# A change to a kernel

A Trainium2 kernel in raw Bass. Each change is traced through the code before it is run; then its result is given, and at the end why.

## The inputs

From the reference program:

~~~python
kernel_name = 'mk_adj_ffn_d4_adj_r2_f04b1a'
~~~

The reference program's inputs, by name, type and shape:

~~~text
x: float32 [16, 512, 128]
adj: int32 [16, 512, 512]
L0_gnn_Wq: float32 [128, 128]
L0_gnn_bq: float32 [128]
L0_gnn_Wk: float32 [128, 128]
L0_gnn_bk: float32 [128]
L0_gnn_Wv: float32 [128, 128]
L0_gnn_bv: float32 [128]
L0_gnn_Wo: float32 [128, 128]
L0_gnn_bo: float32 [128]
L0_ffn_W_ih: float32 [512, 128]
L0_ffn_W_hh: float32 [512, 128]
L0_ffn_b_ih: float32 [512]
L0_ffn_b_hh: float32 [512]
L0_ffn_W_lin: float32 [2, 128]
L0_ffn_b_lin: float32 [2]
L0_ffn_fw_att: float32 [1, 128]
L0_ffn_bw_att: float32 [1, 128]
L1_gnn_Wqkv: float32 [384, 128]
L1_gnn_bqkv: float32 [384]
L1_gnn_Wo: float32 [128, 128]
L1_gnn_bo: float32 [128]
L1_gnn_ln1_g: float32 [128]
L1_gnn_ln1_b: float32 [128]
L1_gnn_W1: float32 [512, 128]
L1_gnn_b1: float32 [512]
L1_gnn_W2: float32 [128, 512]
L1_gnn_b2: float32 [128]
L1_gnn_ln2_g: float32 [128]
L1_gnn_ln2_b: float32 [128]
L1_ffn_attention_mask: float32 [8, 1, 1, 2048]
L1_ffn_wr: float32 [128, 1]
L1_ffn_br: float32 [1]
L1_ffn_w1: float32 [128, 512]
L1_ffn_b1: float32 [512]
L1_ffn_w2: float32 [512, 128]
L1_ffn_b2: float32 [128]
L2_gnn_W: float32 [128, 128]
L2_gnn_a: float32 [256]
L2_ffn_Wr: float32 [128, 8]
L2_ffn_br: float32 [8]
L2_ffn_ln_g: float32 [8, 128]
L2_ffn_ln_b: float32 [8, 128]
L2_ffn_W1: float32 [8, 128, 512]
L2_ffn_b1: float32 [8, 512]
L2_ffn_W2: float32 [8, 512, 128]
L2_ffn_b2: float32 [8, 128]
L3_gnn_W: float32 [128, 128]
L3_gnn_a: float32 [1, 256]
L3_ffn_ln1_w: float32 [128]
L3_ffn_ln2_w: float32 [128]
L3_ffn_wq: float32 [128, 128]
L3_ffn_wk: float32 [64, 128]
L3_ffn_wv: float32 [64, 128]
L3_ffn_wo: float32 [128, 128]
L3_ffn_router_w: float32 [8, 128]
L3_ffn_w1: float32 [8, 341, 128]
L3_ffn_w2: float32 [8, 128, 341]
L3_ffn_w3: float32 [8, 341, 128]
~~~

## The kernel

This version passes the check below. Parts that the changes do not touch are left out, as marked.

~~~python
from contextlib import ExitStack
import numpy as np
import concourse.bass as bass
from concourse import mybir
F32 = mybir.dt.float32
BF16 = mybir.dt.bfloat16
I32 = mybir.dt.int32
ALU = mybir.AluOpType
ACT = mybir.ActivationFunctionType
AX = mybir.AxisListType
P = 128
B = 16
N = 512
D = 128
T = N // P
BIG = 1e30
LN_EPS = 1e-5
class Mem:
    def __init__(self, nc, ctx, tag):
        self.nc, self.ctx, self.tag, self.sems = nc, ctx, tag, []
        ctx.callback(self.clear)
    def sb(self, name, shape, dt=F32):
        return self.ctx.enter_context(self.nc.sbuf_tensor(f"{self.tag}_{name}", shape, dt))
    def ps(self, name, shape=(P, 512), dt=F32):
        return self.ctx.enter_context(self.nc.psum_tensor(f"{self.tag}_{name}", list(shape), dt))
# ... lines 26 to 28 left out
    def clear(self):
        numbers = sorted(sem.num for sem in self.sems)
        first = min(numbers, default=0)
        for n, after in zip(numbers, numbers[1:] + [None]):
            if after != n + 1:
                self.nc.gpsimd.sem_clear(range(first, n + 1))
                first = after
        self.nc.all_engine_barrier()
class Chain:
    def __init__(self, engine, sem, base=0):
        self.engine, self.sem, self.base, self.n = engine, sem, base, 0
    def step(self, ins):
        ins.then_inc(self.sem, 1)
        self.n += 1
    def settle(self):
        self.engine.wait_ge(self.sem, self.base + self.n)
class Core:
    def __init__(self, nc, ctx, dram):
# ... lines 47 to 50 left out
        self.x_stat = m.sb("x_stat", [P, B, T, 2])
# ... lines 52 to 54 left out
        self.ident_bf = m.sb("ident_bf", [P, P], BF16)
        self.passed = {nc.vector.engine: m.sem("passed_dve"), nc.gpsimd.engine: m.sem("passed_pool")}
# ... lines 57 to 66 left out
def apart(engine, core):
    engine.sem_inc(core.passed[engine.engine], 1)
class Spare:
    def __init__(self, core, k):
        self.region, self.at = core.params[k % 2], SPAN[k][1] - SPAN[k][0]
    def sb(self, shape, dt=F32):
# ... lines 73 to 94 left out
def spans():
    place, span, at = {}, [], 0
# ... lines 97 to 106 left out
def row_stats(dve, chain, core, six, two, tile):
    for t in range(T):
        chain.step(dve.bn_stats(six[:, t, :], tile[:, t, :]))
    chain.settle()
    apart(dve, core)
    for t in range(T):
        chain.step(dve.bn_aggr(two[:, t, :], six[:, t, :]))
WRITE_STEPS = 2 * T + 3
def write_x(dve, chain, core, b, change, base, upd, six, two):
    chain.step(dve.tensor_tensor(upd[:, :, :], change, base, ALU.add))
    chain.settle()
    apart(dve, core)
    chain.step(dve.tensor_copy(core.x_res[:, b], upd[:, :, :]))
    row_stats(dve, chain, core, six, two, upd)
    chain.settle()
    apart(dve, core)
    chain.step(dve.tensor_copy(core.x_stat[:, b], two[:, :, :]))
    chain.settle()
def rsqrt_stats(pool, done, rstd, shift, stat, scratch, half, eps, rms=False):
    pool.memset(half, -0.5).then_inc(done, 1)
    if rms:
        pool.tensor_tensor(shift, stat[:, :, :, 0], stat[:, :, :, 0], ALU.mult).then_inc(done, 1)
# ... lines 129 to 140 left out
    pool.tensor_tensor(shift, stat[:, :, :, 0], rstd, ALU.mult).then_inc(done, 1)
    pool.wait_ge(done, 4)
    pool.tensor_scalar(shift, shift, -1.0, None, ALU.mult).then_inc(done, 1)
    pool.wait_ge(done, 5)
def over_features(ap):
    return ap.unsqueeze(2).broadcast_to([P, T, D])
def flat(ap):
    return ap.rearrange("p a b -> p (a b)")
def load_stage(core):
    nc = core.nc
    with ExitStack() as ctx:
        m = Mem(nc, ctx, "load")
        six = m.sb("six", [P, T, 6])
        two = m.sb("two", [P, T, 2])
        x_in = [m.sem(f"x_in{b}") for b in range(B)]
        ones_set, ident_set, bf_set, chain_sem = m.sem("ones_set"), m.sem("ident_set"), m.sem("bf_set"), m.sem("chain")
        block = ctx.enter_context(nc.Block())
# ... lines 158 to 164 left out
        def _(pool):
            pool.memset(core.ident[:, :], 0.0).then_inc(ones_set, 1)
            pool.wait_ge(ones_set, 1)
            pool.affine_select(out=core.ident[:, :], in_=core.ident[:, :], compare_op=ALU.not_equal, fill=1.0,
                               base=0, pattern=[[-1, P]], channel_multiplier=1).then_inc(ident_set, 1)
            pool.wait_ge(ident_set, 1)
            pool.tensor_copy(core.ident_bf[:, :], core.ident[:, :]).then_inc(bf_set, 1)
        @block.vector
        def _(dve):
            chain = Chain(dve, chain_sem)
            for b in range(B):
                dve.wait_ge(x_in[b], 16)
                row_stats(dve, chain, core, six, two, core.x_res[:, b])
# ... lines 178 to 183 stand in the diff
        m = Mem(nc, ctx, tag)
        items = 4 * T * groups
        rstd, shift = m.sb("rstd", [P, B, T]), m.sb("shift", [P, B, T])
        scratch, half = m.sb("scratch", [P, B, T]), m.sb("half", [P, B, T])
# ... lines 188 to 207 stand in the diff
        rinv = m.sb("rinv", [P, T, 4])
        ctx_tok = spare.sb([P, T, D])
        ctxT = spare.sb([P, N])
        upd = spare.sb([P, T, D])
        six, two = m.sb("six", [P, T, 6]), m.sb("two", [P, T, 2])
        misc = [m.ps(f"misc{i}") for i in range(2)]
        score = [m.ps(f"score{i}") for i in range(2)]
        tpose = [m.ps(f"tpose{i}") for i in range(2)]
        o_ps = [m.ps(f"o{g}") for g in range(2)]
# ... lines 217 to 225 stand in the diff
            cos, sin, ln1w = core.param(k, "cos"), core.param(k, "sin"), core.param(k, "ln1w")
        else:
            bq, bk, bv, bo = (core.param(k, w + tag[-1]) for w in ("bq", "bk", "bv", "bo"))
        block = ctx.enter_context(nc.Block())
        @block.sync
        def _(sp):
            core.load_params(sp, k + 1)
            if rope:
                return
            adj = core.dram["adj"].rearrange("b (t p) n -> b p t n", p=P)
            sp.dma_start(adj_raw[:, :, :], adj[0]).then_inc(S["adj_in"], 16)
            with sp.Fori(1, B) as b:
                sp.wait_ge(S["adj_free"], b)
                sp.dma_start(adj_raw[:, :, :], adj[b]).then_inc(S["adj_in"], 16)
        @block.gpsimd
        def _(pool):
# ... lines 242 to 257 stand in the diff
                pool.tensor_tensor(xn[s][:, :, :], xn[s][:, :, :], over_features(shift[:, b]), ALU.add)\
                    .then_inc(S["xn_ready"], 1)
                pool.wait_ge(S["adj_in"], 16 * (b + 1))
                apart(pool, core)
                if sym:
                    pool.tensor_scalar(mask[s][:, :, :], adj_raw[:, :, :], 0.0, None, ALU.is_gt)\
                        .then_inc(S["adj_free"], 1)
                else:
                    pool.tensor_scalar(mask[s][:, :, :], adj_raw[:, :, :], 0.0, BIG, ALU.is_equal, ALU.mult)\
                        .then_inc(S["adj_free"], 1)
            with pool.Fori(0, B // 2) as j:
                for s in range(2):
                    graph(j * 2 + s, s)
        @block.tensor
        def _(pe):
# ... lines 273 to 315 stand in the diff
                half_n = (items * b) // 2 if isinstance(b, int) else b * (items // 2)
                pe.wait_ge(S["probT_act"] if n % 2 == 0 else S["probT_dve"], half_n + n // 2 + 1)
                for u in range(keys(n // 4 % T)):
                    last = pe.transpose(tpose[n % 2][:, u * P:(u + 1) * P], prob[:, n % PR, u * P:(u + 1) * P],
                                        core.ident[:, :])
                last.then_inc(S["prob_free"], 1)
# ... lines 322 to 328 stand in the diff
                for u in range(T):
                    for j in range(4):
                        first = u * P if rope else 0
# ... lines 332 to 367 stand in the diff
            act.wait_ge(core.params_in[k], 16)
            if rope:
                act.mul(ncos[:, :], cos, -scale).then_inc(S["const_set"], 1)
                act.mul(nsin[:, :], sin, -scale).then_inc(S["const_set"], 1)
# ... lines 372 to 378 stand in the diff
                    act.wait_ge(S["pv_done"], groups * b + n // (4 * T) + 1)
                t, j = n // 4 % T, n % 4
# ... lines 381 to 423 stand in the diff
                    dve.memset(q[j][:, :], 0.0).then_inc(S["zeros_set"], 1)
            dve.memset(v32[:, :, :, :], 0.0).then_inc(S["rot_ready"], 1)
# ... lines 426 to 432 stand in the diff
                dve.memset(v32[:, :, :, head_dim:head_dim + 1], 1.0).then_inc(S["rot_ready"], 1)
            def copy_probT(b, n):
                dve.wait_ge(S["prob_free"], items * b + n + 1 + PR)
                if n % (4 * T) == 1:
                    dve.wait_ge(S["pv_done"], groups * b + n // (4 * T) + 1)
                t, j = n // 4 % T, n % 4
# ... lines 439 to 524 stand in the diff
    CB = C * B
    CHUNKS = N // C
    GATE = [0, 1, 3, 2]
    with ExitStack() as ctx:
        m = Mem(nc, ctx, "lstm")
        rstd, shift = m.sb("rstd", [P, B, T]), m.sb("shift", [P, B, T])
        scratch, half = m.sb("scratch", [P, B, T]), m.sb("half", [P, B, T])
        xn = [m.sb(f"xn{s}", [P, T, D]) for s in range(2)]
        xT = m.sb("xT", [P, N * B])
# ... lines 534 to 547 left out
        logit0, gated, sums, before, after = (m.sb(n, [P, N]) for n in ("logit0", "gated", "sums", "before", "after"))
        upd = m.sb("upd", [P, T, D])
        six, two = m.sb("six", [P, T, 6]), m.sb("two", [P, T, 2])
# ... lines 551 to 558 left out
        S = {n: m.sem(n) for n in names}
        par = lambda name: core.param(k, name)
        block = ctx.enter_context(nc.Block())
# ... lines 562 to 565 left out
        def _(pool):
            rsqrt_stats(pool, S["stat_done"], rstd[:, :, :], shift[:, :, :], core.x_stat, scratch[:, :, :],
                        half[:, :, :], LN_EPS)
            def normalise(b, s):
                pool.wait_ge(S["xt_in_psum"], b + 1)
                pool.tensor_tensor(xn[s][:, :, :], core.x_res[:, b], over_features(rstd[:, b]), ALU.mult)\
                    .then_inc(S["half_mean"], 1)
                pool.wait_ge(S["half_mean"], b + 1)
                pool.tensor_tensor(xn[s][:, :, :], xn[s][:, :, :], over_features(shift[:, b]), ALU.add)\
                    .then_inc(S["xn_ready"], 1)
            with pool.Fori(0, B // 2) as j:
                for s in range(2):
                    normalise(j * 2 + s, s)
# ... lines 579 to 582 left out
            pool.sem_inc(S["hist_saved"], 2)
            with pool.Fori(0, CHUNKS // 2) as it:
# ... lines 585 to 587 left out
        def _(pe):
            pe.sem_inc(S["xt_in_psum"], 2)
# ... lines 590 to 601 left out
            def project(c, n):
                pe.wait_ge(S["xg_ready"], 4 * c + n + 1)
                g = GATE[n]
                pe.matmul(xproj[n % 2][:, 0:CB], par("w_ih")[:, g * P:(g + 1) * P], xT[:, bass.ds(c * CB, CB)],
                          start=True, stop=True).then_inc(S["xproj_done"], 1)
# ... lines 607 to 611 left out
            def recur(step, t):
                for part, sem in enumerate(("hi_ready", "mid_ready", "lo_ready")):
# ... lines 614 to 643 left out
            def back(b):
                pe.wait_ge(S["out_ready"], b + 1)
                for t in range(T):
                    last = pe.transpose(tpose[0][:, t * P:(t + 1) * P], before[:, t * P:(t + 1) * P], core.ident[:, :])
                last.then_inc(S["out_in_psum"], 1)
# ... lines 649 to 653 left out
        def _(act):
            act.sem_inc(S["xT_act"], 1)
            act.sem_inc(S["xg_ready"], 2)
            act.wait_ge(core.params_in[k], 16)
            with act.Fori(0, B // 2) as j:
                act.wait_ge(S["xt_in_psum"], j * 2 + 1 + 2)
                act.copy(xT[:, :].rearrange("p (t b) -> p b t", b=B)[:, j * 2, :], tpose[0][:, :]).then_inc(S["xT_act"], 1)
# ... lines 661 to 665 left out
            def step(g, t):
                act.wait_ge(S["gates_done"], g + 1)
                bank = gates[t % 2]
                act.activation(sig[:, :, :], bank[:, 0:3 * B].rearrange("p (g b) -> p g b", b=B), ACT.Sigmoid)\
                    .then_inc(S["sig_ready"], 1)
                act.activation(gc[:, 0, :], bank[:, 3 * B:4 * B], ACT.Tanh).then_inc(S["tg_ready"], 1)
                act.wait_ge(S["c_ready"], g + 1)
                act.activation(tanh_c[:, :], gc[:, 1, :], ACT.Tanh).then_inc(S["tc_ready"], 1)
# ... lines 674 to 771 left out
def ffn1_stage(core, k):
    nc = core.nc
    H = 4
    with ExitStack() as ctx:
# ... lines 776 to 782 left out
        upd = m.sb("upd", [P, T, D])
        six, two = m.sb("six", [P, T, 6]), m.sb("two", [P, T, 2])
# ... lines 785 to 791 left out
        S = {n: m.sem(n) for n in names}
# ... lines 793 to 798 left out
        def _(pool):
# ... lines 800 to 803 left out
            def first(b, s):
# ... lines 805 to 854 left out
            def graph(b, s):
                act.wait_ge(S["y_in_psum"], b + 1)
                act.copy(yT[s][:, :], tp[s][:, :]).then_inc(S["yT_ready"], 1)
                for n in range(H):
                    act.wait_ge(S["hid_done"], H * b + n + 1)
                    act.activation(hid[s][:, n, :], hid_ps[n % 2][:, :], ACT.Relu, bias=par("f1b1")[:, n:n + 1])\
                        .then_inc(S["hid_free"], 1)
# ... lines 862 to 865 left out
        def _(dve):
# ... lines 867 to 869 left out
            def graph(b, s):
# ... lines 871 to 881 left out
                for t in range(T):
                    ins = dve.bn_aggr(rstat[s][:, t, :], six[:, t, :])
# ... lines 884 to 899 left out
class Rows:
    def __init__(self, m, core, S, source, shifted=True):
        self.core, self.S, self.source, self.shifted = core, S, source, shifted
# ... lines 903 to 908 left out
    def normalise(self, pool, b, s):
        S, xn = self.S, self.xn[s][:, :, :]
        pool.wait_ge(S["xn_free"], b + 1)
        if not self.shifted:
            pool.tensor_tensor(xn, self.source[:, b], over_features(self.rstd[:, b]), ALU.mult).then_inc(S["xn_ready"], 1)
            return
        pool.tensor_tensor(xn, self.source[:, b], over_features(self.rstd[:, b]), ALU.mult).then_inc(S["half_mean"], 1)
        pool.wait_ge(S["half_mean"], b + 1)
        pool.tensor_tensor(xn, xn, over_features(self.shift[:, b]), ALU.add).then_inc(S["xn_ready"], 1)
    NAMES = ["stat_done", "xn_free", "half_mean", "xn_ready"]
def pairs(engine, graph, first=0, last=B):
# ... lines 920 to 924 left out
        last = pe.transpose(bank[:, t * P:(t + 1) * P], tile[:, t, :], core.ident[:, :])
    return last
def mod_stage(core, k):
# ... lines 928 to 930 left out
    with ExitStack() as ctx:
# ... lines 932 to 934 left out
        S = {n: m.sem(n) for n in names}
        rows_ = Rows(m, core, S, core.x_res)
        xT = [m.sb(f"xT{s}", [P, N]) for s in range(2)]
# ... lines 938 to 945 left out
        upd = m.sb("upd", [P, T, D])
        six, two = m.sb("six", [P, T, 6]), m.sb("two", [P, T, 2])
# ... lines 948 to 987 left out
        def _(act):
            act.sem_inc(S["hid_free"], 2)
            act.wait_ge(core.params_in[k], 16)
            def graph(b, s):
                act.wait_ge(S["xt_done"], b + 1)
                act.copy(xT[s][:, :], tp[:, :]).then_inc(S["xT_ready"], 1)
                for n in range(H):
                    act.wait_ge(S["hid_done"], H * b + n + 1)
                    act.activation(hid[s][:, n, :], hid_ps[n % 2][:, :], ACT.Gelu_apprx_tanh,
                                   bias=par("mb1")[:, n:n + 1]).then_inc(S["hid_free"], 1)
# ... lines 998 to 1041 left out
        S = {n: m.sem(n) for n in names}
        rows_ = Rows(m, core, S, core.x_res)
        adj_raw = m.sb("adj_raw", [P, T, N], I32)
        mask = [m.sb(f"mask{s}", [P, T, N], BF16) for s in range(2)]
        xT = m.sb("xT", [P, N])
# ... lines 1047 to 1053 left out
        total, rinv = m.sb("total", [P, T]), m.sb("rinv", [P, T])
        probT = m.sb("probT", [P, T, T, P])
        y = m.sb("y", [P, T, D])
        upd = m.sb("upd", [P, T, D])
        six, two = m.sb("six", [P, T, 6]), m.sb("two", [P, T, 2])
        tp, h_ps, s_ps, t_ps, o_ps = (m.ps(n) for n in ("tp", "h_ps", "s_ps", "t_ps", "o_ps"))
# ... lines 1060 to 1075 left out
            def graph(b, s):
                rows_.normalise(pool, b, s)
                pool.wait_ge(S["adj_in"], 16 * (b + 1))
                pool.wait_ge(S["x_done"], b + 1)
                apart(pool, core)
                pool.tensor_scalar(mask[s][:, :, :], adj_raw[:, :, :], 0.0, -BIG, ALU.is_le if i == 2 else ALU.is_equal,
                                   ALU.mult).then_inc(S["adj_free"], 1)
# ... lines 1083 to 1086 left out
            pe.sem_inc(S["pv_done"], 1)
# ... lines 1088 to 1148 left out
            def copy_probT(b, t):
                act.wait_ge(S["prob_turned"], T * b + t + 1)
                if t == 0:
                    act.wait_ge(S["pv_done"], b + 1)
                act.copy(probT[:, t, :, :].rearrange("p u q -> p (u q)"), tpose[t % 2][:, :]).then_inc(S["probT_act"], 1)
# ... lines 1154 to 1203 left out
E_ = 8
TOP = 2
def prep_stage(core, k, kind):
# ... lines 1207 to 1209 left out
    R = B * T
# ... lines 1211 to 1214 left out
        S = {n: m.sem(n) for n in names}
        rows_ = Rows(m, core, S, core.x_res if renorm else core.mid, shifted=renorm)
        xT = [m.sb(f"xT{s}", [P, N]) for s in range(2)]
        six, two = m.sb("six", [P, T, 6]), m.sb("two", [P, T, 2])
# ... lines 1219 to 1222 left out
            prob = m.sb("prob", [P, R, E_])
# ... lines 1224 to 1342 left out
def moe_stage(core, k, swiglu, store=False):
# ... lines 1344 to 1356 left out
        S = {n: m.sem(n) for n in names}
        rows_ = Rows(m, core, S, core.mid, shifted=not swiglu)
        xT = [m.sb(f"xT{s}", [P, N]) for s in range(2)]
# ... lines 1360 to 1362 left out
        upd = m.sb("upd", [P, T, D])
        six, two = m.sb("six", [P, T, 6]), m.sb("two", [P, T, 2])
# ... lines 1365 to 1398 left out
            def front(b, s):
                pe.wait_ge(S["xn_ready"], b + 1)
                turn(pe, core, tp, rows_.xn[s]).then_inc(S["xn_free"], 1)
# ... lines 1402 to 1458 left out
            def front(b, s):
                act.wait_ge(S["xn_free"], b + 1 + 2)
                if swiglu:
                    ins = act.activation(xT[s][:, :], tp[:, :], ACT.Identity, scale=par("ln2w"))
                else:
                    ins = act.copy(xT[s][:, :], tp[:, :])
                ins.then_inc(S["xT_ready"], 1)
# ... lines 1466 to 1560 left out
    moe_stage(core, 9, True, store=True)
# ... lines 1562 to 1582 left out
    cos, sin = np.cos(freqs).T.astype(np.float32), np.sin(freqs).T.astype(np.float32)
# ... lines 1584 to 1587 left out
    for tag, ws, bs, wo, bo in (
        ("0", [a["L0_gnn_W" + c] for c in "qkv"], [a["L0_gnn_b" + c] for c in "qkv"], a["L0_gnn_Wo"], a["L0_gnn_bo"]),
        ("1", [qkv[i * D:(i + 1) * D] for i in range(3)], [bqkv[i * D:(i + 1) * D] for i in range(3)], a["L1_gnn_Wo"], a["L1_gnn_bo"]),
    ):
# ... lines 1592 to 1624 left out
    for name, (at, n) in PLACE.items():
        out[:, at:at + n] = w[name]
    return out
def kernel(**inputs):
# ... lines 1629 to 1633 left out
    dram = {n: nc.dram_tensor(n, v.shape, mybir.dt.from_np(v.dtype), kind="ExternalInput").ap() for n, v in sent.items()}
    dram["out"] = nc.dram_tensor("out", (B, N, D), F32, kind="ExternalOutput").ap()
# ... lines 1636 to 1639 left out
~~~

## The check

Each version is built for the chip and then run in the instruction-level simulator with its race detector on. The run must end, and the outputs must be finite and agree with the reference within bounds. A version can fail by a data race, a semaphore race, a deadlock, NaN or inf, wrong values, a read of memory that it has not written, or a refusal by the build. The simulator fills memory that was never written with NaN and refuses most reads of bytes that still belong to an earlier tile.

## Change 1, to the kernel above

~~~diff
--- before.py
+++ after.py
@@ -178,6 +178,12 @@
                 chain.settle()
                 apart(dve, core)
                 chain.step(dve.tensor_copy(core.x_stat[:, b], two[:, :, :]))
+def all_graphs(engine, graph):
+    graph(0, 0, first=True)
+    with engine.Fori(0, B // 2 - 1) as j:
+        for s in (1, 0):
+            graph(j * 2 + 2 - s, s)
+    graph(B - 1, 1, last=True)
 def mha_stage(core, k, tag, heads, head_dim, groups, scale, out_res, sym=False, rope=False, from_xn=False):
     nc = core.nc
     with ExitStack() as ctx:
@@ -188,20 +194,19 @@
         spare = Spare(core, k)
         adj_raw = None if rope else spare.sb([P, T, N], I32)
         mask = [m.sb(f"mask{s}", [P, T, N], BF16) for s in range(1 if rope else 2)]
-        either = spare.sb([P, T, N], BF16) if sym else None
         xn = [spare.sb([P, T, D]) for s in range(2)]
         xT = spare.sb([P, N])
         neg_bq = m.sb("neg_bq", [P, 2])
-        qT = [[m.sb(f"qT{g}{j}", [P, N]) for j in range(4)] for g in range(groups)]
-        kT = [m.sb(f"kT{g}", [P, N]) for g in range(groups)]
+        qT = [[m.sb(f"qT{g}{j}", [P, N]) for j in range(4)] for g in range(2)]
+        kT = [m.sb(f"kT{g}", [P, N]) for g in range(2)]
         v32 = m.sb("v32", [P, T, heads, 32])
         PR = 4
         LAG = 3
         prob = m.sb("prob", [P, PR, N])
         bias = m.sb("bias", [P, PR])
-        ncos, nsin, part = (m.sb("ncos", [P, N]), m.sb("nsin", [P, N]), m.sb("part", [P, 4, N])) if rope else (None,) * 3
-        total = m.sb("total", [P, T, 4])
-        projections = 4 if rope else 2 * groups
+        ncos, nsin, part = (m.sb("ncos", [P, N]), m.sb("nsin", [P, N]), spare.sb([P, 4, N])) if rope else (None,) * 3
+        total = [m.sb(f"total{s}", [P, T, 4]) for s in range(2)]
+        projections = 4
         keys = lambda t: t + 1 if rope else T
         probT = m.sb("probT", [P, 4, T, N]) if rope or from_xn else core.mid[:, :, :, :].rearrange("p (j u) t d -> p j u (t d)", j=4)
         oT = [spare.sb([P, N]) for g in range(groups)]
@@ -217,9 +222,14 @@
         names = ["stat_done", "half_mean", "adj_in", "mask_ready", "xn_ready", "batch_free", "xt_in_psum", "xT_ready",
                  "proj_done", "qk_ready", "v_ready", "score_done", "score_taken", "prob_ready", "prob_free",
                  "probT_act", "probT_dve", "pv_done", "oT_ready", "back_done", "ctx_ready", "ctxt_in_psum",
-                 "ctxT_ready", "attn_done", "chain", "const_set", "sym_raw", "sym_done", "sym_taken", "adj_free", "rot_ready",
+                 "ctxT_ready", "attn_done", "chain", "const_set", "sym_chain", "tail", "adj_zero", "sym_done", "v_done", "adj_free", "rot_ready",
                  "zeros_set"]
         S = {n: m.sem(n) for n in names}
+        if rope:
+            at = {"values": 3, "back": 4, "ctx": 6, "out": 8, "v": 9, "rows": 11, "early": (13, 14)}
+        else:
+            at = {"values": 3, "back": 5, "ctx": 8, "out": 10, "v": 11, "late": (12, 13), "rows": 20, "early": (22, 24),
+                  "adj": 26}
         wq, wk, wv, wo = (core.param(k, w + tag[-1]) for w in ("wq", "wk", "wv", "wo"))
         if rope:
             wqr, wkr = core.param(k, "wqr3"), core.param(k, "wkr3")
@@ -242,16 +252,17 @@
             rsqrt_stats(pool, S["stat_done"], rstd[:, :, :], shift[:, :, :], core.stat2 if rope else core.x_stat,
                         scratch[:, :, :], half[:, :, :], 1e-6 if rope else LN_EPS, rms=rope)
             if rope:
-                pool.memset(mask[0][:, :, :], 0.0).then_inc(S["sym_raw"], 1)
-                pool.wait_ge(S["sym_raw"], 1)
+                pool.memset(mask[0][:, :, :], 0.0).then_inc(S["adj_zero"], 1)
+                pool.wait_ge(S["adj_zero"], 1)
                 pool.affine_select(out=mask[0][:, :, :], in_=mask[0][:, :, :], compare_op=ALU.is_ge, fill=BIG, base=0,
                                    pattern=[[P, T], [-1, N]], channel_multiplier=1).then_inc(S["adj_free"], 1)
             def graph(b, s):
-                pool.wait_ge(S["batch_free"], b + 1)
                 if rope:
+                    pool.wait_ge(S["xT_ready"], b + 1)
                     pool.tensor_tensor(xn[s][:, :, :], core.mid[:, b], over_features(rstd[:, b]), ALU.mult)\
                         .then_inc(S["xn_ready"], 1)
                     return
+                pool.wait_ge(S["batch_free"], b + 1)
                 pool.tensor_tensor(xn[s][:, :, :], core.x_res[:, b], over_features(rstd[:, b]), ALU.mult)\
                     .then_inc(S["half_mean"], 1)
                 pool.wait_ge(S["half_mean"], b + 1)
@@ -273,43 +284,54 @@
             pe.sem_inc(S["prob_free"], PR)
             pe.sem_inc(S["pv_done"], 1)
             pe.wait_ge(core.params_in[k], 16)
-            def front(b, s):
+            def rows_in(b, s):
                 pe.wait_ge(S["xn_ready"], b + 1)
+                if rope:
+                    pe.wait_ge(S["v_ready"], b + 1)
+                else:
+                    pe.wait_ge(S["qk_ready"], projections * b + 1)
                 for t in range(T):
                     last = pe.transpose(misc[0][:, t * P:(t + 1) * P], xn[s][:, t, :], core.ident[:, :])
                 last.then_inc(S["xt_in_psum"], 1)
-                pe.wait_ge(S["xT_ready"], b + 1)
-                uses = [wq, wqr, wk, wkr] if rope else [wq[:, g * P:(g + 1) * P] for g in range(groups)] + [wk[:, g * P:(g + 1) * P] for g in range(groups)]
-                for n, w in enumerate(uses):
-                    if n == 0:
+            def project(b, n):
+                if rope:
+                    w = (wq, wqr, wk, wkr)[n]
+                else:
+                    w = (wq, wk)[n % 2][:, n // 2 * P:(n // 2 + 1) * P]
+                if n == 0:
+                    pe.wait_ge(S["xT_ready"], b + 1 + 2)
+                    if rope:
                         pe.wait_ge(S["batch_free"], b + 2)
-                    if n >= 2:
-                        pe.wait_ge(S["qk_ready"], projections * b + n - 1)
-                    pe.matmul(misc[(n + 1) % 2][:, :], w, xT[:, :], start=True, stop=True).then_inc(S["proj_done"], 1)
-                n = len(uses)
-                pe.wait_ge(S["qk_ready"], projections * b + n - 1)
-                for t in range(T):
-                    last = pe.matmul(misc[(n + 1) % 2][:, t * D:(t + 1) * D], xT[:, t * P:(t + 1) * P], wv,
-                                     start=True, stop=True)
-                last.then_inc(S["proj_done"], 1)
-                if sym:
-                    pe.wait_ge(S["adj_free"], b + 1)
-                    for t in range(T):
-                        pe.wait_ge(S["sym_taken"], T * b + t + 1)
-                        bank = o_ps[0][:, 0:N // 2].bitcast(BF16)
-                        for u in range(T):
-                            last = pe.transpose(bank[:, u * P:(u + 1) * P], mask[s][:, u, t * P:(t + 1) * P],
-                                                core.ident_bf[:, :])
-                        last.then_inc(S["sym_done"], 1)
-            def scores(b, n):
+                elif n == 2 and not rope:
+                    pe.wait_ge(S["batch_free"], b + 2)
+                elif n == 3 and not rope:
+                    pe.wait_ge(S["v_ready"], b + 1 + 1)
+                elif n >= 2:
+                    pe.wait_ge(S["qk_ready"], projections * b + n - 1 + 1)
+                pe.matmul(misc[(n + 1) % 2][:, :], w, xT[:, :], start=True, stop=True).then_inc(S["proj_done"], 1)
+            def project_v(b):
+                for t in range(T):
+                    last = pe.matmul(misc[0][:, t * D:(t + 1) * D], xT[:, t * P:(t + 1) * P], wv, start=True, stop=True)
+                last.then_inc(S["v_done"], 1)
+            def turn_adj(b, s):
+                pe.wait_ge(S["adj_free"], b + 1)
+                pe.wait_ge(S["qk_ready"], projections * b + 2 + 1)
+                for t in range(T):
+                    bank = misc[t // 2][:, :].bitcast(BF16)
+                    for u in range(T):
+                        last = pe.transpose(bank[:, t % 2 * N + u * P:t % 2 * N + (u + 1) * P],
+                                            mask[s][:, u, t * P:(t + 1) * P], core.ident_bf[:, :])
+                last.then_inc(S["sym_done"], 1)
+            def scores(b, s, n):
                 g, t, j = n // (4 * T), n // 4 % T, n % 4
-                if n == 0:
-                    pe.wait_ge(S["qk_ready"], projections * (b + 1))
                 if n == 0 and rope:
                     pe.wait_ge(S["rot_ready"], 2 * b + 4)
+                elif n % (4 * T) == 0:
+                    pe.wait_ge(S["qk_ready"], projections * b + 2 * g + 2 + 1)
                 pe.wait_ge(S["score_taken"], items * b + n + 1)
                 width = keys(t) * P
-                pe.matmul(score[n % 2][:, 0:width], qT[g][j][:, t * P:(t + 1) * P], kT[g][:, 0:width], start=True, stop=True)\
+                pair = s if rope else g
+                pe.matmul(score[n % 2][:, 0:width], qT[pair][j][:, t * P:(t + 1) * P], kT[pair][:, 0:width], start=True, stop=True)\
                     .then_inc(S["score_done"], 1)
             def transposes(b, n):
                 pe.wait_ge(S["prob_ready"], items * b + n + 1)
@@ -322,7 +344,7 @@
             def values(b, g):
                 done = b * (items // 2) + 2 * T * (g + 1) + 1
                 if g == 0:
-                    pe.wait_ge(S["v_ready"], b + 1)
+                    pe.wait_ge(S["v_ready"], b + 1 + 1)
                 pe.wait_ge(S["oT_ready"], groups * b + g + 1)
                 pe.wait_ge(S["probT_act"], done)
                 pe.wait_ge(S["probT_dve"], done)
@@ -332,36 +354,66 @@
                         last = pe.matmul(o_ps[g][32 * j:32 * j + 32, first:], v32[:, u, 4 * g + j, :], probT[:, j, u, first:],
                                          start=(u == 0), stop=(u == T - 1))
                 last.then_inc(S["pv_done"], 1)
-            def back(b):
+            def back_rows(b):
                 for g in range(groups):
                     pe.wait_ge(S["oT_ready"], groups * (b + 1) + g + 1)
-                    if g == 0:
-                        pe.wait_ge(S["v_ready"], b + 1)
                     for t in range(T):
                         last = pe.transpose(misc[g][:, t * P:(t + 1) * P], oT[g][:, t * P:(t + 1) * P], core.ident[:, :])
                     last.then_inc(S["back_done"], 1)
+            def turn_ctx(b):
                 pe.wait_ge(S["ctx_ready"], groups * (b + 1))
                 for t in range(T):
                     last = pe.transpose(misc[0][:, t * P:(t + 1) * P], ctx_tok[:, t, :], core.ident[:, :])
                 last.then_inc(S["ctxt_in_psum"], 1)
+            def project_out(b):
                 pe.wait_ge(S["ctxT_ready"], b + 1)
                 for t in range(T):
                     last = pe.matmul(misc[1][:, t * D:(t + 1) * D], ctxT[:, t * P:(t + 1) * P], wo, start=True, stop=True)
                 last.then_inc(S["attn_done"], 1)
-            def graph(b, s):
-                front(b, s)
-                for n in range(items + LAG):
-                    if n < items:
-                        scores(b, n)
+            def graph(b, s, first=False, last=False):
+                for n in range(items):
+                    scores(b, s, n)
+                    if n == at["values"] and not first:
+                        values(b - 1, groups - 1)
+                    if n == at["values"] + 4 * T:
+                        values(b, 0)
                     if n >= LAG:
-                        if (n - LAG) % (4 * T) == 0 and n > LAG:
-                            values(b, (n - LAG) // (4 * T) - 1)
                         transposes(b, n - LAG)
-                values(b, groups - 1)
-                back(b)
-            with pe.Fori(0, B // 2) as j:
-                for s in range(2):
-                    graph(j * 2 + s, s)
+                    elif not first:
+                        transposes(b - 1, items + n - LAG)
+                    if not first:
+                        if n == at["back"]:
+                            back_rows(b - 1)
+                        if n == at["ctx"]:
+                            turn_ctx(b - 1)
+                        if n == at["out"]:
+                            project_out(b - 1)
+                    if n == at["v"]:
+                        project_v(b)
+                    if not rope and n in at["late"]:
+                        project(b, 2 + at["late"].index(n))
+                    if not last:
+                        if n == at["rows"]:
+                            rows_in(b + 1, 1 - s)
+                        if n in at["early"]:
+                            early(b + 1, at["early"].index(n))
+                        if sym and n == at["adj"]:
+                            turn_adj(b + 1, 1 - s)
+            def early(b, part):
+                for n in (2 * part, 2 * part + 1) if rope else (part,):
+                    project(b, n)
+            rows_in(0, 0)
+            early(0, 0)
+            early(0, 1)
+            if sym:
+                turn_adj(0, 0)
+            all_graphs(pe, graph)
+            for n in range(items - LAG, items):
+                transposes(B - 1, n)
+            values(B - 1, groups - 1)
+            back_rows(B - 1)
+            turn_ctx(B - 1)
+            project_out(B - 1)
         @block.scalar
         def _(act):
             act.sem_inc(S["probT_act"], 1)
@@ -372,7 +424,7 @@
             else:
                 act.mul(neg_bq[:, 0:groups], bq, -scale).then_inc(S["const_set"], 1)
                 act.wait_ge(S["const_set"], 1)
-                act.wait_ge(S["zeros_set"], 4 * groups)
+                act.wait_ge(S["zeros_set"], 8)
             def copy_probT(b, n):
                 act.wait_ge(S["prob_free"], items * b + n + 1 + PR)
                 if n % (4 * T) == 0:
@@ -381,43 +433,68 @@
                 act.copy(probT[:, j, 0:keys(t), t * P:(t + 1) * P],
                          tpose[0][:, 0:keys(t) * P].rearrange("p (u q) -> p u q", u=keys(t)))\
                     .then_inc(S["probT_act"], 1)
-            def graph(b, s):
-                for n in range(0 if rope else 2 * groups):
-                    act.wait_ge(S["proj_done"], (2 * groups + 1) * b + n + 1)
-                    g, is_k = n % groups, n >= groups
-                    if is_k:
-                        ins = act.activation(kT[g][:, :], misc[(n + 1) % 2][:, :], ACT.Identity, bias=bk[:, g:g + 1])
-                    else:
-                        for j in range(4):
-                            rows = slice(32 * j, 32 * j + 32)
-                            ins = act.activation(qT[g][j][rows, :], misc[(n + 1) % 2][rows, :], ACT.Identity,
-                                                 bias=neg_bq[rows, g:g + 1], scale=-scale)
-                    ins.then_inc(S["qk_ready"], 1)
-                for n in range(items + LAG):
-                    if n < items:
-                        act.wait_ge(S["score_taken"], items * b + n + 1 + 2)
-                        tile = prob[:, n % PR, 0:keys(n // 4 % T) * P]
-                        sums = {"accum_out": total[:, n // 4, n % 4:n % 4 + 1]} if rope else {}
-                        act.activation(tile, tile, ACT.Exp, bias=bias[:, n % PR:n % PR + 1], scale=-1.0, **sums)\
-                            .then_inc(S["prob_ready"], 1)
-                    if n >= LAG and (n - LAG) % 2 == 0:
-                        copy_probT(b, n - LAG)
-                for g in range(groups):
-                    act.wait_ge(S["pv_done"], groups * b + g + 1 + 1)
-                    act.copy(oT[g][:, :], o_ps[g][:, :]).then_inc(S["oT_ready"], 1)
+            def take_qk(b, n):
+                act.wait_ge(S["proj_done"], projections * b + n + 1)
+                g, bank = n // 2, misc[(n + 1) % 2]
+                if n % 2:
+                    ins = act.activation(kT[g][:, :], bank[:, :], ACT.Identity, bias=bk[:, g:g + 1])
+                else:
+                    for j in range(4):
+                        rows = slice(32 * j, 32 * j + 32)
+                        ins = act.activation(qT[g][j][rows, :], bank[rows, :], ACT.Identity, bias=neg_bq[rows, g:g + 1],
+                                             scale=-scale)
+                ins.then_inc(S["qk_ready"], 1)
+            def take_o(b, g):
+                act.wait_ge(S["pv_done"], groups * b + g + 1 + 1)
+                act.copy(oT[g][:, :], o_ps[g][:, :]).then_inc(S["oT_ready"], 1)
+            def take_ctx(b):
                 act.wait_ge(S["ctxt_in_psum"], b + 1)
                 act.copy(ctxT[:, :], misc[0][:, :]).then_inc(S["ctxT_ready"], 1)
+            def graph(b, s, first=False, last=False):
+                for n in range(items):
+                    act.wait_ge(S["score_taken"], items * b + n + 1 + 2)
+                    tile = prob[:, n % PR, 0:keys(n // 4 % T) * P]
+                    sums = {"accum_out": total[s][:, n // 4, n % 4:n % 4 + 1]} if rope else {}
+                    act.activation(tile, tile, ACT.Exp, bias=bias[:, n % PR:n % PR + 1], scale=-1.0, **sums)\
+                        .then_inc(S["prob_ready"], 1)
+                    if (n - LAG) % 2 == 0:
+                        if n >= LAG:
+                            copy_probT(b, n - LAG)
+                        elif not first:
+                            copy_probT(b - 1, items + n - LAG)
+                    if not first:
+                        if n == at["values"] + 1:
+                            take_o(b - 1, groups - 1)
+                        if n == at["ctx"] + 1:
+                            take_ctx(b - 1)
+                    if rope:
+                        continue
+                    if n == at["values"] + 4 * T + 1:
+                        take_o(b, 0)
+                    if n - 1 in at["late"]:
+                        take_qk(b, 2 + at["late"].index(n - 1))
+                    if not last and n - 1 in at["early"]:
+                        take_qk(b + 1, at["early"].index(n - 1))
             act.sem_inc(S["oT_ready"], groups)
-            with act.Fori(0, B // 2) as j:
-                for s in range(2):
-                    graph(j * 2 + s, s)
+            if not rope:
+                act.sem_inc(S["qk_ready"], 1)
+                take_qk(0, 0)
+                take_qk(0, 1)
+            all_graphs(act, graph)
+            for n in range(items - LAG, items):
+                if n % 2 == 0:
+                    copy_probT(B - 1, n)
+            take_o(B - 1, groups - 1)
+            take_ctx(B - 1)
         @block.vector
         def _(dve):
             dve.sem_inc(S["batch_free"], 2)
             dve.sem_inc(S["score_taken"], 2)
             dve.sem_inc(S["probT_dve"], 1)
-            if sym:
-                dve.sem_inc(S["sym_taken"], 1)
+            dve.sem_inc(S["xT_ready"], 2)
+            dve.sem_inc(S["v_ready"], 1)
+            if rope:
+                dve.sem_inc(S["qk_ready"], 1)
             dve.wait_ge(core.params_in[k], 16)
             for q in qT:
                 for j in range(4):
@@ -426,7 +503,7 @@
             dve.wait_ge(S["rot_ready"], 1)
             if rope:
                 dve.sem_inc(S["rot_ready"], 1)
-                dve.wait_ge(S["zeros_set"], 4 * groups)
+                dve.wait_ge(S["zeros_set"], 8)
                 dve.wait_ge(S["const_set"], 2)
                 dve.wait_ge(S["adj_free"], 1)
             else:
@@ -439,86 +516,140 @@
                 dve.tensor_copy(probT[:, j, 0:keys(t), t * P:(t + 1) * P],
                                 tpose[1][:, 0:keys(t) * P].rearrange("p (u q) -> p u q", u=keys(t)))\
                     .then_inc(S["probT_dve"], 1)
-            def graph(b, s):
-                chain = Chain(dve, S["chain"], b * CHAIN)
+            def take_rows(b):
                 dve.wait_ge(S["xt_in_psum"], b + 1)
                 if rope:
                     dve.tensor_scalar(xT[:, :], misc[0][:, :], ln1w, None, ALU.mult).then_inc(S["xT_ready"], 1)
-                    for n, table in enumerate((ncos[:, :], nsin[:, :], cos, sin)):
-                        dve.wait_ge(S["proj_done"], 5 * b + n + 1)
-                        dve.tensor_tensor(part[:, n, :], misc[(n + 1) % 2][:, :], table, ALU.mult).then_inc(S["qk_ready"], 1)
-                    dve.wait_ge(S["qk_ready"], 4 * (b + 1))
-                    dve.tensor_tensor(kT[0][:, :], part[:, 2, :], part[:, 3, :], ALU.add).then_inc(S["rot_ready"], 1)
-                    for j in range(4):
-                        rows = slice(32 * j, 32 * j + 32)
-                        ins = dve.tensor_tensor(qT[0][j][rows, :], part[rows, 0, :], part[rows, 1, :], ALU.add)
-                    ins.then_inc(S["rot_ready"], 1)
                 else:
                     dve.tensor_copy(xT[:, :], misc[0][:, :]).then_inc(S["xT_ready"], 1)
-                dve.wait_ge(S["proj_done"], (projections + 1) * (b + 1))
+            def rotate(b, s, half_):
+                for n in (2 * half_, 2 * half_ + 1):
+                    dve.wait_ge(S["proj_done"], 4 * b + n + 1)
+                    dve.tensor_tensor(part[:, n, :], misc[(n + 1) % 2][:, :], (ncos[:, :], nsin[:, :], cos, sin)[n], ALU.mult)\
+                        .then_inc(S["qk_ready"], 1)
+                dve.wait_ge(S["qk_ready"], 4 * b + 2 * half_ + 2 + 1)
+                if half_ == 1:
+                    dve.tensor_tensor(kT[s][:, :], part[:, 2, :], part[:, 3, :], ALU.add).then_inc(S["rot_ready"], 1)
+                    return
+                for j in range(4):
+                    rows = slice(32 * j, 32 * j + 32)
+                    ins = dve.tensor_tensor(qT[s][j][rows, :], part[rows, 0, :], part[rows, 1, :], ALU.add)
+                ins.then_inc(S["rot_ready"], 1)
+            def take_v(b):
+                dve.wait_ge(S["v_done"], b + 1)
+                got = misc[0][:, :].rearrange("p (t h d) -> p t h d", t=T, h=heads)
                 if rope:
-                    dve.tensor_copy(v32[:, :, :, :], misc[1][:, :].rearrange("p (t h d) -> p t h d", t=T, h=heads))\
-                        .then_inc(S["v_ready"], 1)
+                    dve.tensor_copy(v32[:, :, :, :], got).then_inc(S["v_ready"], 1)
                 else:
-                    dve.tensor_tensor(v32[:, :, :, 0:head_dim],
-                                      misc[1][:, :].rearrange("p (t h d) -> p t h d", t=T, h=heads),
+                    dve.tensor_tensor(v32[:, :, :, 0:head_dim], got,
                                       bv.rearrange("p (h d) -> p h d", h=heads).unsqueeze(1).broadcast_to([P, T, heads, head_dim]),
                                       ALU.add).then_inc(S["v_ready"], 1)
-                if sym:
+            def join_adj(b, s, piece):
+                chain = Chain(dve, S["sym_chain"], b * (T + 3) + (0, 1, 2, 2 + T)[piece])
+                if piece < 2:
+                    if piece == 0:
+                        dve.wait_ge(S["sym_done"], b + 1)
+                    pair = mask[s][:, 2 * piece:2 * piece + 2, :]
+                    chain.step(dve.tensor_tensor(pair, pair, misc[piece][:, :].bitcast(BF16).rearrange("p (t n) -> p t n", t=2), ALU.add))
+                elif piece == 2:
+                    chain.settle()
                     for t in range(T):
-                        dve.wait_ge(S["sym_done"], T * b + t + 1)
-                        dve.tensor_tensor(either[:, t, :], mask[s][:, t, :], o_ps[0][:, 0:N // 2].bitcast(BF16), ALU.add)\
-                            .then_inc(S["sym_taken"], 1)
-                    dve.wait_ge(S["sym_taken"], T * (b + 1) + 1)
-                    for t in range(T):
-                        own = either[:, t, t * P:(t + 1) * P]
+                        own = mask[s][:, t, t * P:(t + 1) * P]
                         chain.step(dve.tensor_tensor(own, own, core.ident_bf[:, :], ALU.add))
+                else:
                     chain.settle()
-                    chain.step(dve.tensor_scalar(either[:, :, :], either[:, :, :], 0.0, BIG, ALU.is_equal, ALU.mult))
+                    chain.step(dve.tensor_scalar(mask[s][:, :, :], mask[s][:, :, :], 0.0, BIG, ALU.is_equal, ALU.mult))
                     chain.settle()
-                    apart(dve, core)
-                else:
-                    dve.wait_ge(S["adj_free"], 1 if rope else b + 1)
-                    apart(dve, core)
-                for n in range(items + LAG):
-                    if n < items:
-                        t = n // 4 % T
-                        dve.wait_ge(S["score_done"], items * b + n + 1)
-                        dve.wait_ge(S["prob_free"], items * b + n + 1)
-                        apart(dve, core)
-                        allowed = either if sym else mask[0] if rope else mask[s]
-                        width = keys(t) * P
-                        dve.tensor_tensor_reduce(prob[:, n % PR, 0:width], score[n % 2][:, 0:width], allowed[:, t, 0:width], 1.0, 3e38,
-                                                 ALU.add, ALU.min, bias[:, n % PR:n % PR + 1])\
-                            .then_inc(S["score_taken"], 1)
-                    if n >= LAG and (n - LAG) % 2 == 1:
-                        copy_probT(b, n - LAG)
+            def normalise(b, s):
+                chain = Chain(dve, S["chain"], b * groups)
                 for g in range(groups):
                     dve.wait_ge(S["back_done"], groups * b + g + 1)
                     o = misc[g][:, :].rearrange("p (t j c) -> p t j c", t=T, j=4)
-                    chain.step(dve.reciprocal(rinv[:, :, :], total[:, :, :] if rope else o[:, :, :, head_dim]))
+                    chain.step(dve.reciprocal(rinv[:, :, :], total[s][:, :, :] if rope else o[:, :, :, head_dim]))
                     chain.settle()
                     dve.tensor_tensor(ctx_tok[:, :, 4 * g * head_dim:4 * (g + 1) * head_dim].rearrange("p t (j c) -> p t j c", j=4),
                                       o[:, :, :, 0:head_dim], rinv[:, :, :].unsqueeze(3).broadcast_to([P, T, 4, head_dim]),
                                       ALU.mult).then_inc(S["ctx_ready"], 1)
                     dve.wait_ge(S["ctx_ready"], groups * b + g + 1)
+            def take_out(b, s):
                 dve.wait_ge(S["attn_done"], b + 1)
                 base = core.mid[:, b] if rope else xn[s][:, :, :] if from_xn else core.x_res[:, b]
-                chain.step(dve.tensor_tensor(upd[:, :, :], misc[1][:, :].rearrange("p (t d) -> p t d", t=T), base, ALU.add))
-                chain.settle()
-                if not rope:
-                    chain.step(dve.tensor_tensor(upd[:, :, :], upd[:, :, :], bo.unsqueeze(1).broadcast_to([P, T, D]), ALU.add))
+                dve.tensor_tensor(upd[:, :, :], misc[1][:, :].rearrange("p (t d) -> p t d", t=T), base, ALU.add)\
+                    .then_inc(S["batch_free"], 1)
+            def finish(b, piece):
+                before = (0, 1, 2, 2 + T // 2, 2 + T, 2 + 2 * T)[piece]
+                chain = Chain(dve, S["tail"], b * (2 * T + 3) + before)
+                if piece == 0:
+                    dve.wait_ge(S["batch_free"], b + 1 + 2)
+                    if rope:
+                        dve.sem_inc(S["tail"], 1)
+                    else:
+                        chain.step(dve.tensor_tensor(upd[:, :, :], upd[:, :, :], bo.unsqueeze(1).broadcast_to([P, T, D]), ALU.add))
+                elif piece == 1:
                     chain.settle()
-                row_stats(dve, chain, core, six, two, upd)
-                chain.step(dve.tensor_copy(out_res[:, b], upd[:, :, :]))
-                chain.settle()
-                apart(dve, core)
-                dve.tensor_copy(core.x_stat[:, b], two[:, :, :]).then_inc(S["batch_free"], 1)
-                assert chain.n == CHAIN, chain.n
-            CHAIN = groups + (1 if rope else 2) + 2 * T + 1 + (T + 1 if sym else 0)
-            with dve.Fori(0, B // 2) as j:
-                for s in range(2):
-                    graph(j * 2 + s, s)
+                    apart(dve, core)
+                    chain.step(dve.tensor_copy(out_res[:, b], upd[:, :, :]))
+                elif piece in (2, 3):
+                    for t in (2 * piece - 4, 2 * piece - 3):
+                        chain.step(dve.bn_stats(six[:, t, :], upd[:, t, :]))
+                elif piece == 4:
+                    chain.settle()
+                    apart(dve, core)
+                    for t in range(T):
+                        chain.step(dve.bn_aggr(two[:, t, :], six[:, t, :]))
+                else:
+                    chain.settle()
+                    apart(dve, core)
+                    chain.step(dve.tensor_copy(core.x_stat[:, b], two[:, :, :]))
+            def graph(b, s, first=False, last=False):
+                dve.wait_ge(S["adj_free"], 1 if rope else b + 1)
+                for n in range(items):
+                    t = n // 4 % T
+                    dve.wait_ge(S["score_done"], items * b + n + 1)
+                    dve.wait_ge(S["prob_free"], items * b + n + 1)
+                    apart(dve, core)
+                    allowed = mask[0] if rope else mask[s]
+                    width = keys(t) * P
+                    dve.tensor_tensor_reduce(prob[:, n % PR, 0:width], score[n % 2][:, 0:width], allowed[:, t, 0:width], 1.0, 3e38,
+                                             ALU.add, ALU.min, bias[:, n % PR:n % PR + 1])\
+                        .then_inc(S["score_taken"], 1)
+                    if (n - LAG) % 2 == 1:
+                        if n >= LAG:
+                            copy_probT(b, n - LAG)
+                        elif not first:
+                            copy_probT(b - 1, items + n - LAG)
+                    if not first:
+                        if n == at["back"] + 1:
+                            normalise(b - 1, 1 - s)
+                        if n == at["out"] + 1:
+                            take_out(b - 1, 1 - s)
+                        if 0 <= n - at["out"] - 2 < 6:
+                            finish(b - 1, n - at["out"] - 2)
+                    if n == at["v"] + 1:
+                        take_v(b)
+                    if not last:
+                        if n == at["rows"] + 1:
+                            take_rows(b + 1)
+                        if rope and n - 1 in at["early"]:
+                            rotate(b + 1, 1 - s, at["early"].index(n - 1))
+                        if sym and n in JOIN:
+                            join_adj(b + 1, 1 - s, JOIN.index(n))
+            JOIN = [at["adj"] + i for i in (1, 2, 3, 5)] if sym else []
+            take_rows(0)
+            if rope:
+                rotate(0, 0, 0)
+                rotate(0, 0, 1)
+            if sym:
+                for piece in range(4):
+                    join_adj(0, 0, piece)
+            all_graphs(dve, graph)
+            for n in range(items - LAG, items):
+                if n % 2 == 1:
+                    copy_probT(B - 1, n)
+            normalise(B - 1, 1)
+            take_out(B - 1, 1)
+            for piece in range(6):
+                finish(B - 1, piece)
 def lstm_stage(core, k):
     nc = core.nc
     C = 16
~~~

### Trace

1. Hunks in order.
   - New `all_graphs` peels graph 0 and graph B-1; the loop runs j = 0..6 with s in (1, 0).
   - Allocation: `either` goes, `qT`/`kT` always have 2 pairs, `part` moves to spare, `total` is doubled, `projections = 4`.
   - Semaphores: `sym_chain`, `tail`, `adj_zero`, `v_done` are added, with the slot table `at`.
   - Pool: rope waits on `xT_ready` in place of `batch_free`.
   - PE: `front` is split into `rows_in`, `project`, `project_v`, `turn_adj`; `back` into three; work for b-1 and b+1 is placed inside graph b.
   - ACT: `take_qk`, `take_o`, `take_ctx`.
   - DVE: seeds for `xT_ready` (2), `v_ready` (1), `qk_ready` (1); new `take_rows`, `rotate`, `join_adj`, `normalise`, `take_out`, `finish`.

2. Graph indices. `graph(j * 2 + 2 - s, s)`: j=0 gives (1,1), (2,0); j=6 gives (13,1), (14,0); then (15,1). Parity matches s in every trip.

3. Does the in-place mask lose the raw adjacency early? `turn_adj` waits `adj_free` b+1 and reads `mask[s]`; `join_adj` piece 0 waits `sym_done` b+1, which follows all sixteen transposes. Each bank takes two rows of 512 bf16 elements, 1024 × 2 = 2048 bytes, exactly one bank. Chain bases 0, 1, 2, 6 with T+3 = 7 steps match 1+1+4+1. Pool refills `mask[s]` for b only at `batch_free` b+1, meaning `take_out(b-2)` is done, after every score read of b-2. Closed.

4. Do `misc` banks collide in the non-rope stage? In graph b, PE uses both banks at n=5, bank 0 at 8, bank 1 at 10, bank 0 at 11 (V), bank 1 at 12 (n=2), bank 0 at 13 (n=3).
   - `project(b, 2)` waits `batch_free` b+2. With seed 2, that asks for b take-outs, so `take_out(b-1)`, which DVE issues at n=11 of the same graph. For b=0 it asks for 2, the seed. Met.
   - `project(b, 3)` waits `v_ready` b+2, seed 1 plus b+1 takes; `take_v(b)` is at n=12. Met.
   - `rows_in(b+1)` at 20 waits `qk_ready` 4(b+1)+1, seed 1 plus all four takes of b; the last is on ACT at n=14. Met.
   - `project(b+1, 0)` waits `xT_ready` b+4, seed 2 plus b+2 takes; `take_rows(b+1)` is at n=21. Met.
   - `project(b+1, 1)` writes bank 0 after the copy that `xT_ready` reports.

   The non-rope stage keeps its turns.

5. The DVE tail. `finish` waits `batch_free` b+3 after `take_out(b)`, count 2+b+1. The steps are 1+1+2+2+4+1 = 11 = 2T+3, matching bases 0, 1, 2, 4, 6, 10. In rope, `sem_inc(S["tail"], 1)` stands in for the bias add. Consistent.

6. Rope first trips: groups is 1, likely, as the table fits 16 items. Prologue: `rows_in(0, 0)` waits `xn_ready` 1 and `v_ready` 1 (seed). `take_rows(0)` brings `xT_ready` to 3. `early(0, 0)` calls `project(0, 0)`, whose waits are `xT_ready` 3 and `batch_free` 2. Both are met, the second by `dve.sem_inc(S["batch_free"], 2)`. `project(0, 2)` waits `qk_ready` 2, seed 1 plus one product; met. The rotations then bring `rot_ready` to 4, and `scores(0, 0, 0)` waits 2·0+4. Met.

7. Rope graph 0, continued. n=9: `project_v(0)`; DVE's `take_v(0)` at n=10 makes `v_ready` 2. n=11: `rows_in(1, 1)` waits `v_ready` 2; met. DVE's `take_rows(1)` at n=12 makes `xT_ready` 4. n=13: `early(1, 0)` calls `project(1, 0)`: `xT_ready` 1+1+2 = 4 is met. Then comes
   `if rope: pe.wait_ge(S["batch_free"], b + 2)` with b = 1, so the value asked for is 3.

8. Who can bring `batch_free` to 3? The increments of `batch_free` in the new stage are the seed of 2 and `take_out`'s `.then_inc(S["batch_free"], 1)`. The old increment on the `x_stat` copy was removed, and `finish` counts on `tail`. So 3 needs `take_out(0)`. In `graph(0, 0, first=True)` DVE skips it under `if not first`; it calls `take_out(b - 1, 1 - s)` at `n == at["out"] + 1`, that is n=9 of graph 1.

9. Can DVE reach n=9 of graph 1 while PE stands at n=13 of graph 0? Before finishing graph 0, DVE's `rotate(1, 1, 0)` at n=14 waits `proj_done` 4·1+0+1 = 5. That needs `project(1, 0)`, the matmul behind the very wait on 3. The prologue's four projections leave `proj_done` at 4. Even past that, `take_out(0)` waits `attn_done` 1, from `project_out(0)` at n=8 of PE graph 1. PE issues its stream in program order, so neither comes. PE waits for DVE's take-out; DVE waits for PE's projection. `batch_free` stays at 2.

10. Is the same wait harmless elsewhere? In step 4 it is called with the current b and asks for `take_out(b-1)`. In rope `project` is called one graph ahead, so b+2 becomes a demand for the take-out of the graph still being scored. A middle trip agrees: graph 7 at n=13 would ask for 10, with seed 2 plus seven take-outs (0..6) = 9. The prologue alone passes, since b=0 asks only for the seed.

11. Could an unseen line raise `batch_free`? The PE, ACT and DVE setup of this stage is printed and shows no other increment; Pool has none either.

12. Other places, briefly. `total[s]` is written for b while `normalise(b-1, 1-s)` reads the other copy. `kT[s]`/`qT[s]` are doubled for the rotated b+1. `prob` slots stay gated by `prob_free`. The Trainium skill on debugging hangs names an unsatisfiable set of semaphore waits as a usual kernel-level cause, and step 9 is one. The spare-region total cannot be formed, as the `SPAN` lines are left out; this change drops `either` (4096 bytes per partition) and adds `part` in rope (8192 bytes).

13. Forecast: the adjacency stages should go through; the rope stage should stop in graph 0 at n=13, on every schedule, with PE waiting for `batch_free` 3 and DVE for `proj_done` 5. No certain earlier fault was found.

Verdict before the run: it deadlocks (chance of passing: 4 in 100).

### Result

The version deadlocked.

~~~text
DeadlockException: Deadlock detected!
simulate(): machine quiescent with 22 timeline(s) still parked — deadlock:
  Core 0: DVE waits for PE, PE waits for DVE.
  The program has branches, so an instruction said to be still to come may never run.
  Core 0: DVE is stuck at I-16821 (EventSemaphore, just before kernel.py:613): mha3_score_done (Sem237) is 14 and must be >= 15. PE I-15707 (Matmult, kernel.py:334) would add 1, but comes 2 instructions after I-15704, where PE is stuck; 49 more instructions would add to it.
  Core 0: PE is stuck at I-15704 (Matmult, kernel.py:311): mha3_batch_free (Sem243) is 2 and must be >= 3. DV
~~~

## Trying a fix

Steps 7 and 8 found it: PE stuck at mha3_batch_free, 2 against 3, in `project(1, 0)`. DVE stops just before step 9's point, at score_done 14 against 15. Bank `misc[1]` needs only `take_out(b - 2)`, count b + 1; non-rope `n == 2` stays.

~~~diff
--- before.py
+++ after.py
@@ -302,5 +302,5 @@
                     pe.wait_ge(S["xT_ready"], b + 1 + 2)
                     if rope:
-                        pe.wait_ge(S["batch_free"], b + 2)
+                        pe.wait_ge(S["batch_free"], b + 1)
                 elif n == 2 and not rope:
                     pe.wait_ge(S["batch_free"], b + 2)
~~~

For b = 0 and 1 the seed of 2 is enough; for b = 2 onward the wait asks for `take_out(b - 2)`, issued at n=9 of graph b - 1, before the projection at n=13. That read is the last of `misc[1]`, so the bank stays guarded. The next take-out is ordered after this wait. Remaining risk: a later rope fault that the deadlock hid, or one resting on left-out lines; the other printed rope counts and bank turns agree. Chance of passing: 88 in 100.

The patched version passed the check.

The run confirms that the rope stage and the stages behind it now finish without a reported race; the patched version was not run on a chip. The patch cures the fault: the wait still asks for the take-out that frees `misc[1]`, and the projection one graph ahead stays. It gives up nothing of the change. The printed lines show no other place to mend.

## Why change 1 failed

The rule is from the code: a wait must not need an increment that lies behind it. Before the change the same `b + 2` stood in `front(b, s)`, run in graph b itself, where it asked for the end of graph b-1. The Trainium skill's page on debugging hangs lists an unsatisfiable set of semaphore waits as a usual cause, so a chip would hang too (not run).

The trace in hindsight. The forecast of a deadlock in the rope stage at n=13 of graph 0 was right on PE's side. Steps 7 and 8 decided it, with the program order of step 9.

One detail is false. Step 9 says "DVE waits for PE's projection" and step 13 says "DVE for `proj_done` 5". At n = 14 DVE first runs `dve.wait_ge(S["score_done"], items * b + n + 1)`, so it never reaches `rotate(1, 1, 0)`. The reported cycle closes there: `scores(0, 0, 14)`, which would raise `score_done` to 15, stands behind PE's wait on `batch_free`. The `proj_done` wait is a later wait on DVE's way to `take_out(0)`, not part of the cycle that stopped the run.

Step 6's "groups is 1" is inferred, as the calls are left out; the reported counts fit it. Step 12's space total stays open in the trace, but the program was built and simulated. The patched version passed, so no later fault was hidden behind this one that the check could find.

To carry over. When a change calls a helper one iteration ahead, recount each wait in it against the seed and the increments issued before that new place; a threshold right for the current graph can demand work that lies behind the wait.
